# A change to a kernel

A Trainium2 kernel in raw Bass. Each change is traced through the code before it is run; then its result is given, and at the end why.

## The inputs

From the reference program:

~~~python
kernel_name = 'mk_hybrid_d1_jaxref_r4_5c62de'
~~~

The reference program's inputs, by name, type and shape:

~~~text
L0_attn_a_x: float32 [4, 512, 512]
L0_attn_a_gamma: float32 [512]
L0_attn_a_beta: float32 [512]
L0_attn_a_W1: float32 [128, 512]
L0_attn_a_b1: float32 [128]
L0_attn_a_W2: float32 [64, 128]
L0_attn_a_b2: float32 [64]
L0_attn_a_W3: float32 [1, 64]
L0_attn_a_b3: float32 [1]
L0_attn_a_Wqkv: float32 [192, 512]
L0_attn_a_bqkv: float32 [192]
L0_attn_a_Wout: float32 [512, 64]
L0_attn_a_bout: float32 [512]
L0_attn_b_W_attn: float32 [512, 1536]
L0_attn_b_W_proj: float32 [512, 512]
L0_attn_b_lambda_q1: float32 [512]
L0_attn_b_lambda_k1: float32 [512]
L0_attn_b_lambda_q2: float32 [512]
L0_attn_b_lambda_k2: float32 [512]
L0_ffn_w_gate_up: float32 [4096, 512]
L0_ffn_w_down: float32 [512, 2048]
~~~

## The kernel

This version passes the check below. Parts that the changes do not touch are left out, as marked.

~~~python
from collections import Counter
from contextlib import ExitStack
import concourse.bass as bass
from concourse import mybir
ALU = mybir.AluOpType
ACT = mybir.ActivationFunctionType
AX = mybir.AxisListType
F32 = mybir.dt.float32
F32R = mybir.dt.float32r
BF16 = mybir.dt.bfloat16
F16 = mybir.dt.float16
P = 128
B, S, D = 4, 512, 512
NT = S // P
ND = D // P
F1, F2 = 128, 64
TOPK = max(1, int(S * 0.1))
HA, KA = 32, 64
HB, HDB = 16, 16
INTER = 2048
NI = INTER // P
LN_EPS = 1e-5
LAMBDA_INIT = 0.8 - 0.6 * 1.0
MASKED = -1e30
TAKEN = -3e38
SENTINEL = 3e38
KEPT_ABOVE = -2.9e38
PAD = (-TOPK) % 8
HALVES = 6
STACK = 16 * (HALVES + 1)
class Queue:
    def __init__(self, engine):
        self.engine, self.seen = engine, {}
    def wait_ge(self, sem, value):
        if value > self.seen.get(sem.name, 0):
            self.engine.wait_ge(sem, value)
            self.seen[sem.name] = value
class Chain:
    def __init__(self, queue, sem):
        self.queue, self.sem, self.count = queue, sem, 0
    def __call__(self, instruction):
        self.count += 1
        instruction.then_inc(self.sem, 1)
        self.queue.wait_ge(self.sem, self.count)
def numbered(order):
    seen, nth = Counter(), {}
    for step in order:
        seen[step[0]] += 1
        nth[step] = seen[step[0]]
    return nth
class Core:
    pass
def build(nc, d):
    with ExitStack() as ctx:
# ... lines 55 to 57 left out
        k.pool, k.sp = Queue(nc.gpsimd), Queue(nc.sync)
        queues = (k.pe, k.dve, k.act, k.pool, k.sp)
        def signal(name):
            return ctx.enter_context(nc.semaphore(name))
        def sb(mem, name, shape, dt=F32):
            return mem.enter_context(nc.sbuf_tensor(name, shape, dt))
        k.flag, k.sb = signal, sb
        k.ps = ctx.enter_context(nc.psum_tensor("ps", [P, 8, 512], F32))
        k.x = sb(ctx, "x", [P, B * NT, D])
        k.ident = sb(ctx, "ident", [P, P])
# ... lines 68 to 82 left out
        for step in pair_order:
# ... lines 84 to 86 left out
        for queue in queues:
# ... lines 88 to 96 left out
        order = order_of_attention_a()
        k.nth = numbered(order)
        heads_stage = attention_a(k, p, a, heads_mem, k.nth)
        for n, step in enumerate(order):
# ... lines 101 to 108 left out
        for step in order[n:] + later_units():
# ... lines 110 to 113 left out
        for queue in queues:
# ... lines 115 to 117 left out
        for queue in queues:
# ... lines 119 to 123 left out
        for step in first_unit() + later_units():
            for program in ffn_stage:
                program(*step)
        k.sp.wait_ge(stored, 16 * B)
def load_root(k):
    k.act.wait_ge(k.pool_setup, IDENT_READY)
    k.nc.scalar.activation(k.root_unused[:, :], k.ident[:, 0:1], ACT.Sqrt)
def x_statistics(k, tile):
    k.dve_chain(k.nc.vector.bn_stats(k.x_stats[:, tile, :], k.x[:, tile, :]))
    k.dve_chain(k.nc.vector.bn_aggr(k.x_mv[:, tile, :], k.x_stats[:, tile, :]))
def vector_rsqrt(k, var, sd, r0, t, rs):
    k.dve_chain(k.nc.vector.reciprocal(r0, sd))
    k.dve_chain(k.nc.vector.tensor_tensor(t, r0, r0, ALU.mult))
    k.dve_chain(k.nc.vector.scalar_tensor_tensor(t, t, -0.5, var, ALU.mult, ALU.mult))
    k.dve_chain(k.nc.vector.scalar_tensor_tensor(rs, t, 1.5, r0, ALU.add, ALU.mult))
def x_rsqrt(k, var_made, sd_made, n=1, at=slice(0, B * NT)):
    k.nc.vector.tensor_scalar(k.x_var[:, at], k.x_mv[:, at, 1], LN_EPS, None, ALU.add).then_inc(var_made, 1)
    k.dve.wait_ge(var_made, n)
    k.act.wait_ge(var_made, n)
    k.nc.scalar.activation(k.x_sd[:, at], k.x_var[:, at], ACT.Sqrt).then_inc(sd_made, 1)
    k.dve.wait_ge(sd_made, n)
    vector_rsqrt(k, k.x_var[:, at], k.x_sd[:, at], k.x_r0[:, at], k.x_t[:, at], k.x_rs[:, at])
EARLY_ROWS, LATE_ROWS = slice(0, 2 * NT), slice(2 * NT, B * NT)
CHUNK = 16
CHUNKS = B * HA // CHUNK
LEAD, KEYS_AHEAD = 36, 1
FIRST = ("stats_low", "stats_high", "first_var", "first_root", "y_low", "y_high", "y_stats_low", "y_stats_high",
         "second_var", "second_root", "z_low", "z_high", "turn0", "turn1", "turn2", "turn3", "features", "row_sum",
         "largest", "turn_largest", "spread_largest", "scale", "parts", "upper_halves", "row_bias", "lower_halves")
FIRST_LATER = {0: ("x_low",), 1: ("x_high", "qk"), 3: ("values",), 5: ("qk_low",), 7: ("values_out",)}
NEXT = {8: ("stats_low",), 9: ("stats_high",), 10: ("first_var",), 13: ("first_root",), 14: ("y_low",), 15: ("y_high",),
        16: ("y_stats_low",), 17: ("y_stats_high",), 18: ("second_var", "x_low"), 20: ("x_high",),
        21: ("second_root",), 22: ("z_low",), 23: ("z_high",), 24: ("turn0",), 25: ("turn1",), 26: ("turn2",),
        27: ("turn3",), 29: ("features",), 30: ("row_sum",), 33: ("largest",), 34: ("turn_largest",),
        38: ("spread_largest",), 42: ("scale",), 43: ("parts",), 44: ("upper_halves",), 46: ("row_bias",),
        48: ("lower_halves",), 49: ("qk",), 52: ("qk_low",), 53: ("values",), 57: ("values_out",)}
N_PAIR, NG = 20, 6
def order_of_pairs():
    order = [step for part in FIRST for step in (("project", 0, part), ("split_w2",))[:1 + (part == "turn1")]]
# ... lines 163 to 168 left out
            order.append(("pair", tile, r))
# ... lines 170 to 182 left out
                order += [("project", 0, part) for part in FIRST_LATER.get(at, ())]
            if b + 1 < B:
                order += [("project", b + 1, part) for part in NEXT.get(at, ())]
    order += [("layer2", *step) for step in behind] + [("sim", B * NT - 1)]
    return order + rounds
def order_of_attention_a():
    order = [("own_keys", n) for n in range(KEYS_AHEAD)]
    side, weighted, places, last_tile = [], [], [], [("top", B * NT - 1, i) for i in range(8)]
    maxima = iter([(c, h, pair) for c in range(CHUNKS) for h in range(CHUNK) for pair in range(2)])
    def next_maxima():
        for c, h, pair in [at for at in (next(maxima, None),) if at]:
            order.append(("scores", c, h, pair))
            if pair == 0 and CHUNK * c + h + KEYS_AHEAD < CHUNKS * CHUNK:
                order.append(("own_keys", CHUNK * c + h + KEYS_AHEAD))
            if (h, pair) == (CHUNK - 1, 1):
                places.append(("place", c))
    def place():
        while places and ("scores", places[0][1], CHUNK - 1, 1) not in order[-3:]:
            order.append(places.pop(0))
    for i in range(LEAD):
        next_maxima()
        place()
        if i % 2 == 0 and 0 <= i // 2 - 2 < NT:
            order.append(("turn", 0, i // 2 - 2))
        if i == 2 * CHUNK - 4:
            order.append(("values", 0))
    for c in range(CHUNKS - 1):
        b = c // 2
        if c % 2 == 0 and b + 1 < B:
            side += [("turn", b + 1, t) for t in range(NT)]
        for i in range(2 * CHUNK):
            keys, h = divmod(i, CHUNK)
            if h % 2 == 0:
                next_maxima()
            order += [("exp", c, keys, h, 0), ("exp", c, keys, h, 1)]
            place()
            if h % 2:
                next_maxima()
            if weighted and h % 2 == 0:
                order.append(weighted.pop(0))
                if order[-1][1:] == (c - 1, 1, CHUNK // 4 - 1, 1) and c % 2 == 0:
                    side[:0] = finish_steps(b - 1)
            if h % 4 == 3:
                weighted += [("weighted", c, keys, h // 4, j) for j in range(2)]
            if side and i % 2:
                order.append(side.pop(0))
            if c == 0 and i % 4 == 2:
                order.append(last_tile.pop(0))
            if (c % 2, i) == (0, 16) and b + 1 < B:
                order.append(("values", b + 1))
            if (c, i) == (CHUNKS - 2, 4):
                order.append(("early_root",))
    beside = iter(FIRST_ROWS)
    for h in range(CHUNK):
        for keys in range(2):
            order.append(("last_exp", h, keys))
            if weighted:
                order.append(weighted.pop(0))
        order += next(beside, [])
# ... lines 242 to 248 left out
OF_HEADS = ("own_keys", "values", "turn", "scores", "place", "exp", "last_exp", "weighted", "divide", "feature",
            "project_a", "early_root")
def finish_steps(b):
    steps = []
    for t in range(NT + 2):
        if t < NT:
            steps.append(("divide", b, t))
        if 1 <= t <= NT:
            steps.append(("feature", b, t - 1))
        if t >= 2:
            steps.append(("project_a", b, t - 2))
    return steps
# ... lines 261 to 266 left out
    a.qs = sb(mem, "qs", [STACK, B, 2, S], F32R)
# ... lines 268 to 276 left out
    a.own_keys_made, a.v_aug_made, a.mask_turned, a.scores_done, a.exp_in, a.ex_made, a.weighted_done = (
        signal(n) for n in ("own_keys_made", "v_aug_made", "mask_turned", "scores_done", "exp_in", "ex_made",
                            "weighted_done"))
    a.var_made, a.sd_made = signal("ffn1_var_made"), signal("ffn1_sd_made")
    return a
class AllFree:
    def rows(self, queue):
        return
    exp_banks = keys = last_banks = exponentials = all = rows
class Freed:
    def __init__(self, a):
        self.a = a
    def rows(self, queue):
        queue.wait_ge(self.a.own_keys_made, CHUNKS * CHUNK)
        queue.wait_ge(self.a.v_aug_made, 4 * B)
        queue.wait_ge(self.a.mask_turned, NT * B)
        queue.wait_ge(self.a.scores_done, 2 * CHUNK * CHUNKS)
        queue.wait_ge(self.a.exp_in, 4 * CHUNK * (CHUNKS - 1))
    def exp_banks(self, queue):
        queue.wait_ge(self.a.ex_made, 4 * CHUNK * (CHUNKS - 1))
    def keys(self, queue):
        queue.wait_ge(self.a.exp_in, 4 * CHUNK * (CHUNKS - 1) + 2 * CHUNK)
    def last_banks(self, queue):
        queue.wait_ge(self.a.ex_made, 4 * CHUNK * (CHUNKS - 1) + 2 * CHUNK)
    def exponentials(self, queue):
        self.keys(queue)
        queue.wait_ge(self.a.weighted_done, CHUNK * CHUNKS)
    def all(self, queue):
        self.exponentials(queue)
        queue.wait_ge(self.a.x_added, B * NT)
# ... lines 307 to 370 left out
TURNS = ("turn0", "turn1", "turn2", "turn3")
TOP, LEAST = 2.0 ** 14, 1e-12
SIDE_BANKS = (4, 5)
def pairs(k, p, a):
    nc, d, ps, x = k.nc, k.d, k.ps, k.x
    pe, dve, act, pool, sp, chain = k.pe, k.dve, k.act, k.pool, k.sp, k.dve_chain
    x_dram = d["x"].rearrange("b (t p) n -> b p t n", p=P)
    def side(use):
        return SIDE_BANKS[use % 2]
    SIDE_USES = 8
    def side_free(queue, use):
        b, i = divmod(use - 2, SIDE_USES)
        if b < 0:
            return
        if i < 4:
            queue.wait_ge(p.xn_made, ND * b + i + 1)
        elif i == 4:
            queue.wait_ge(p.parts_made, b + 1)
        elif i == 5:
            queue.wait_ge(p.row_bias_made, b + 1)
        elif i == 6:
            queue.wait_ge(p.qk_split, b + 1)
        else:
            queue.wait_ge(p.v_made, b + 1)
    def turn_largest(n, bank):
        pe.wait_ge(p.largest_made, 2 * n + 1)
        nc.tensor.transpose(ps[0:1, bank, 0:P], p.largest[:, 0:1], k.ident[:, :]).then_inc(p.largest_turned, 1)
    def spread_largest(n, bank):
        pe.wait_ge(p.largest_made, 2 * n + 2)
        nc.tensor.matmul(ps[:, bank, P:P + 1], p.ones_row[:, :], p.largest_one[:, :], start=True,
                         stop=True).then_inc(p.largest_spread, 1)
    def largest_of_all(n, bank):
        dve.wait_ge(p.largest_turned, n + 1)
        nc.vector.tensor_reduce(p.largest_one[:, :], ps[0:1, bank, 0:P], AX.X, ALU.max).then_inc(p.largest_made, 1)
    def scale_of_largest(n, bank, scale):
        dve.wait_ge(p.largest_spread, n + 1)
        chain(nc.vector.tensor_scalar(scale[:, 0:1], ps[:, bank, P:P + 1], LEAST, 1.0 / TOP, ALU.max, ALU.mult))
        chain(nc.vector.reciprocal(scale[:, 0:1], scale[:, 0:1]))
        chain(nc.vector.tensor_scalar(scale[:, 1:2], scale[:, 0:1], -1.0, None, ALU.mult))
    def halves(words):
        return words.bitcast(F16).rearrange("p (s two) -> p s two", two=2)
    for t in range(NT):
        queue = nc.scalar if t % 2 else nc.sync
# ... lines 414 to 421 left out
    nc.sync.dma_start(p.b3_all[:, :], d["b3"].partition_broadcast(P)).then_inc(p.small, 16)
    sp.wait_ge(k.pool_setup, W3_ZERO)
    for half in range(2):
        nc.sync.dma_start(p.w3_slide[F2 * half:F2 * half + F2, 30 + half:31 + half], d["w3_t"]).then_inc(p.small, 16)
# ... lines 426 to 431 left out
    nc.sync.dma_start(a.wout_t[KA:KA + 1, :], d["bout"]).then_inc(a.small, 16)
    nc.gpsimd.memset(k.ident[:, :], 0.0).then_inc(k.pool_setup, 1)
    pool.wait_ge(k.pool_setup, 1)
    nc.gpsimd.affine_select(out=k.ident[:, :], in_=k.ident[:, :], compare_op=ALU.not_equal, fill=1.0, base=0,
                            pattern=[[-1, P]], channel_multiplier=1).then_inc(k.pool_setup, 1)
    pool.wait_ge(k.pool_setup, 2)
    nc.gpsimd.tensor_copy(k.ident_bf[:, :], k.ident[:, :]).then_inc(k.pool_setup, 1)
    nc.gpsimd.memset(p.w3_slide[:, :], 0.0).then_inc(k.pool_setup, 1)
    pool.wait_ge(k.pool_setup, 4)
    nc.gpsimd.memset(p.ones_row[:, :], 1.0).then_inc(k.pool_setup, 1)
    pool.wait_ge(k.pool_setup, 5)
    nc.gpsimd.memset(a.qs[96:STACK, :, :, :].bitcast(F32), 0.0).then_inc(k.pool_setup, 1)
    pool.wait_ge(k.pool_setup, 6)
    nc.gpsimd.memset(a.ks[96:STACK, :, :, :], 1.0).then_inc(k.pool_setup, 1)
    def sim_of(tile):
        return a.last_sim[:, :] if tile == B * NT - 1 else p.sim[:, tile % 2, :]
    def best_of(tile):
        return a.last_best[:, :] if tile == B * NT - 1 else p.best[:, :]
# ... lines 450 to 540 left out
    def vector(kind, *at):
# ... lines 542 to 553 left out
        elif kind == "project":
# ... lines 555 to 588 left out
            elif part == "largest":
# ... lines 590 to 594 left out
                nc.vector.tensor_tensor(p.largest[:, 0:1], p.largest[:, 0:1], p.largest[:, 1:2],
                                        ALU.max).then_inc(p.largest_made, 1)
            elif part == "spread_largest":
                largest_of_all(b + 1, side(uses + 5))
# ... lines 599 to 743 left out
    def gpsimd(kind, *at):
        if kind == "sim":
            tile, = at
            sim = sim_of(tile)
            pool.wait_ge(k.pool_setup, STACKS_EDGED)
            pool.wait_ge(a.mask_made, tile - 1)
            nc.gpsimd.memset(sim[:, S:S + PAD], SENTINEL)
            pool.wait_ge(p.sim_copied, tile + 1)
            nc.gpsimd.affine_select(out=sim[:, 0:S], in_=sim[:, 0:S], compare_op=ALU.not_equal, fill=0.0,
                                    base=(tile % NT) * P, pattern=[[-1, S]],
                                    channel_multiplier=1).then_inc(p.sim_made, 1)
    def sync(kind, *at):
        if kind == "project" and at[1] == "qk_low":
            b = at[0]
            sp.wait_ge(p.qk_split, b + 1)
            for u in range(2):
                for t, (q_src, k_src) in enumerate(((p.qk_hi, p.qk_hi), (p.qk_lo, p.qk_hi), (p.qk_hi, p.qk_lo))):
                    for dst, src, first in ((a.qs, q_src, 0), (a.ks, k_src, KA)):
                        at_u = first + 32 * u
                        nc.sync.dma_start(dst[32 * t:32 * t + 32, b, u, :].bitcast(F32),
                                          src[at_u:at_u + 32, :].bitcast(F32)).then_inc(p.stacked[b % 2], 16)
    return tensor, vector, scalar, gpsimd, sync
def attention_a(k, p, a, mem, nth):
    nc, ps, x = k.nc, k.ps, k.x
    pe, dve, act, pool, sp, chain = k.pe, k.dve, k.act, k.pool, k.sp, k.dve_chain
    sb, signal = k.sb, k.flag
    N_EX, N_KEYS = 16, 28
    EXP_BANKS, OUT_BANK, SIDE_BANK = (4, 5), 6, 7
    GROUPS = CHUNK // 4
    first_keys = sb(mem, "first_keys", [STACK, CHUNK, S], F32R)
    maxes = sb(mem, "maxes", [P, 2, NT, CHUNK])
    max_t = sb(mem, "max_t", [CHUNK, S], F32R)
# ... lines 776 to 786 left out
    scores_done, exp_in, ex_made, weighted_done = a.scores_done, a.exp_in, a.ex_made, a.weighted_done
    edges_made, mask_t_made, maxes_made, maxes_turned, max_t_made, ao_t_made = (
        signal(n) for n in ("edges_made", "mask_t_made", "maxes_made", "maxes_turned", "max_t_made", "ao_t_made"))
# ... lines 790 to 792 left out
    in_place = [signal("maxima_even"), signal("maxima_odd")]
    side_bank, side_before, users, last = {}, {}, 0, {}
    for step in nth:
        if step[0] not in ("turn", "place", "divide", "feature", "project_a"):
            continue
        bank = SIDE_BANK
        if step[0] in ("divide", "feature", "project_a") and step[1] == B - 1:
# ... lines 800 to 802 left out
    def side_free(step):
        before = side_before[step]
        if before is None:
            if side_bank[step] != SIDE_BANK:
                pe.wait_ge(ex_made, LAST_EXP)
                pe.wait_ge(k.ffn_flags["turned_by_dve"], 4)
        elif before[0] == "turn":
            pe.wait_ge(mask_t_made, nth[before])
        elif before[0] == "place":
            pe.wait_ge(max_t_made, nth[before])
        elif before[0] == "divide":
            pe.wait_ge(ao_made, nth[before])
        elif before[0] == "feature":
            pe.wait_ge(feat_made, nth[before])
        else:
            pe.wait_ge(a.x_added, nth[before])
    EDGES = GROUPS + 2
    pe.wait_ge(a.small, a.small_all)
    act.wait_ge(a.small, a.small_all)
    LAST_EXP, ROOMS = 4 * CHUNK * (CHUNKS - 1), N_EX + N_KEYS - CHUNK
    def nth_exp(c, keys, h, j):
        return 2 * (CHUNK * (2 * c + keys) + h) + j
    def own_keys(n):
        i = n % N_KEYS
        return first_keys[:, i, :] if i < CHUNK else more_keys[:, i - CHUNK, :]
    def nth_pair(h, keys):
        return LAST_EXP + 2 * h + keys
    def room(h, keys):
        i = (4 * h + 2 * keys + N_EX) % ROOMS
        return key_rooms[0][:, i - N_EX:i - N_EX + 2, :] if i >= N_EX else ex[:, i:i + 2, :]
    def values_of(c, keys, h, j):
        if c == CHUNKS - 1:
            return room(h, keys)[:, j, :]
        return ex[:, nth_exp(c, keys, h, j) % N_EX, :]
    def room_free(h, keys):
        i = 4 * h + 2 * keys
        if i >= ROOMS:
            group, t = divmod(i - ROOMS, 16)
            act.wait_ge(weighted_done, LAST_EXP // 4 + 4 * group + t % 4 + 2)
        elif i >= N_KEYS - CHUNK:
            act.wait_ge(weighted_done, LAST_EXP // 4)
    def tensor(kind, *at):
        step = (kind, *at)
# ... lines 846 to 852 left out
                                        k.ident_bf[:, :])
            s.then_inc(mask_turned, 1)
        elif kind == "scores":
            c, h, pair = at
            b, u, n = c // 2, c % 2, CHUNK * c + h
            pe.wait_ge(own_keys_made, n + 1)
            pe.wait_ge(maxes_made, 2 * n + pair - 1)
            if h == 0:
                pe.wait_ge(a.mask_made, NT * b + NT)
                for t in range(2 * pair, 2 * pair + 2):
                    nc.tensor.matmul(ps[:, t, :], k.ident_bf[:, :], a.mask[:, NT * b + t, :], start=True, stop=True)
            for t in range(2 * pair, 2 * pair + 2):
                s = nc.tensor.matmul(ps[:, t, :], a.qs[:, b, u, t * P:t * P + P], own_keys(n),
                                     start=False, stop=True, skip_group_check=True)
            s.then_inc(scores_done, 1)
        elif kind == "place":
            c, = at
            pe.wait_ge(maxes_made, 2 * CHUNK * (c + 1))
            side_free(step)
            for t in range(NT):
                s = nc.tensor.transpose(ps[0:CHUNK, SIDE_BANK, t * P:t * P + P], maxes[:, c % 2, t, :], k.ident[:, :])
            s.then_inc(maxes_turned, 1)
        elif kind == "exp":
            c, keys, h, j = at
            b, u, n, t, i = c // 2, c % 2, CHUNK * c + h, 2 * keys + j, nth_exp(*at)
            pe.wait_ge(in_place[c % 2], 16 * (c // 2 + 1))
            pe.wait_ge(ex_made, i - 1)
            if h == 0:
                pe.wait_ge(mask_t_made, NT * b + NT)
                nc.tensor.matmul(ps[:, EXP_BANKS[j], :], k.ident_bf[:, :], mask_t[:, b % 2, t, :], start=True,
                                 stop=True)
            nc.tensor.matmul(ps[:, EXP_BANKS[j], :], own_keys(n)[:, t * P:t * P + P], a.qs[:, b, u, :],
                             start=False, stop=True, skip_group_check=True).then_inc(exp_in, 1)
        elif kind == "last_exp":
            h, keys = at
            c, n = CHUNKS - 1, CHUNK * (CHUNKS - 1) + h
            pe.wait_ge(in_place[c % 2], 16 * (c // 2 + 1))
            pe.wait_ge(maxes_made, 2 * CHUNK * CHUNKS)
            if not key_rooms:
                key_mem.close()
                key_rooms.append(sb(mem, "key_rooms", [P, N_KEYS - CHUNK, S]))
            if h == 0:
                pe.wait_ge(mask_t_made, NT * B)
                for t in range(2 * keys, 2 * keys + 2):
                    nc.tensor.matmul(ps[:, t, :], k.ident_bf[:, :], mask_t[:, (B - 1) % 2, t, :], start=True, stop=True)
            else:
                pe.wait_ge(ex_made, nth_pair(h - 1, keys) + 1)
            for t in range(2 * keys, 2 * keys + 2):
                s = nc.tensor.matmul(ps[:, t, :], own_keys(n)[:, t * P:t * P + P], a.qs[:, B - 1, 1, :],
# ... lines 902 to 928 left out
        elif kind == "feature":
            b, t = at
            pe.wait_ge(ao_made, nth["divide", b, t])
            side_free(step)
            nc.tensor.transpose(ps[0:KA, side_bank[step], 0:P], ao[:, t % 2, :, :].rearrange("p h e -> p (h e)"),
                                k.ident[:, :]).then_inc(ao_turned, 1)
        elif kind == "project_a":
            b, t = at
            pe.wait_ge(feat_made, nth["feature", b, t])
            pe.wait_ge(edges_made, EDGES)
            side_free(step)
            nc.tensor.matmul(ps[:, side_bank[step], :], ao_feat[:, t % 2, :], a.wout_t[:, :], start=True,
                             stop=True).then_inc(out_done, 1)
    def vector(kind, *at):
        step = (kind, *at)
        if kind == "early_root":
            dve.wait_ge(a.x_added, 2 * NT)
            x_rsqrt(k, a.var_made, a.sd_made, 1, EARLY_ROWS)
        elif kind == "scores":
            c, h, pair = at
            dve.wait_ge(scores_done, 2 * (CHUNK * c + h) + pair + 1)
            dve.wait_ge(maxes_turned, c - 1)
            nc.vector.tensor_reduce(maxes[:, c % 2, 2 * pair:2 * pair + 2, h], ps[:, 2 * pair:2 * pair + 2, :], AX.X,
                                    ALU.max).then_inc(maxes_made, 1)
            if at == (0, 8, 0):
                nc.vector.memset(ps[:, OUT_BANK, :], 0.0).then_inc(bank_zero, 1)
        elif kind == "divide":
            b, t = at
            sums = ps[:, side_bank[step], 0:2 * P].rearrange("p (u c r) -> p u c r", u=2, r=32)
            parts = sums[:, :, :, 0:3 * GROUPS].rearrange("p u c (g e) -> p u c g e", e=3)
            den = r_den[:, :].rearrange("p (u g c) -> p u c g", u=2, c=4)
            out = ao[:, t % 2, :, :].rearrange("p (u g c) e -> p u c g e", u=2, c=4)
            dve.wait_ge(sums_turned, nth[step])
            dve.wait_ge(ao_made, nth[step] - 1)
            dve.wait_ge(ao_turned, nth[step] - 2)
            chain(nc.vector.reciprocal(den, parts[:, :, :, :, 2]))
            for e in range(2):
                s = nc.vector.tensor_tensor(out[:, :, :, :, e], parts[:, :, :, :, e], den, ALU.mult)
            s.then_inc(ao_made, 1)
        elif kind == "project_a":
            b, t = at
            dve.wait_ge(out_done, nth[step])
            nc.vector.tensor_tensor(x[:, NT * b + t, :], x[:, NT * b + t, :], ps[:, side_bank[step], :],
                                    ALU.add).then_inc(a.x_added, 1)
            dve.wait_ge(a.x_added, nth[step])
            x_statistics(k, NT * b + t)
    def scalar(kind, *at):
        step = (kind, *at)
        if kind == "turn":
            b, t = at
            act.wait_ge(mask_turned, nth[step])
            act.wait_ge(exp_in, nth_exp(2 * (b - 1), 0, 0, 0))
            nc.scalar.activation(mask_t[:, b % 2, t, :], ps[:, SIDE_BANK, 0:S // 2].bitcast(BF16),
                                 ACT.Copy).then_inc(mask_t_made, 1)
        elif kind == "place":
            c, = at
            act.wait_ge(maxes_turned, c + 1)
            if c > 0:
                act.wait_ge(in_place[(c - 1) % 2], 16 * ((c - 1) // 2 + 1))
            nc.scalar.activation(max_t[:, :], ps[0:CHUNK, SIDE_BANK, :], ACT.Copy,
                                 scale=-1.0).then_inc(max_t_made, 1)
        elif kind == "exp":
            c, keys, h, j = at
            i = nth_exp(*at)
            if i >= N_EX:
                act.wait_ge(weighted_done, 2 * ((i - N_EX) // 8) + j + 1)
            act.wait_ge(exp_in, i + 1)
            nc.scalar.activation(ex[:, i % N_EX, :], ps[:, EXP_BANKS[j], :], ACT.Exp,
                                 scale=2.0 ** -0.5).then_inc(ex_made, 1)
        elif kind == "last_exp":
            h, keys = at
            room_free(h, keys)
# ... lines 1001 to 1003 left out
        elif kind == "weighted" and at[1:] == (1, GROUPS - 1, 1):
            c = at[0]
            act.wait_ge(weighted_done, 4 * GROUPS * (c + 1))
            if c >= 3:
                act.wait_ge(sums_turned, nth["divide", (c - 3) // 2, NT - 1])
            nc.scalar.activation(ao_t[:, c % 3, :], ps[:, OUT_BANK, :], ACT.Copy).then_inc(ao_t_made, 1)
        elif kind == "feature":
            b, t = at
            act.wait_ge(ao_turned, nth[step])
            nc.scalar.activation(ao_feat[0:KA, t % 2, :], ps[0:KA, side_bank[step], 0:P],
                                 ACT.Copy).then_inc(feat_made, 1)
    def gpsimd(kind, *at):
        if kind == "values":
# ... lines 1017 to 1037 left out
            if n >= N_KEYS:
                before, h_before = divmod(n - N_KEYS, CHUNK)
                pool.wait_ge(exp_in, nth_exp(before, 1, h_before, 1) + 1)
            nc.gpsimd.tensor_scalar(own_keys(n), a.ks[:, c // 2, c % 2, :], a.own_step[:, h:h + 1], None,
                                    ALU.mult).then_inc(own_keys_made, 1)
            own_keys_so_far[0] = n + 1
    own_keys_so_far = [0]
    def v_aug_so_far(n):
        before = list(nth)[:list(nth).index(("own_keys", n))]
        return 4 * sum(step[0] == "values" for step in before)
    def sync(kind, *at):
        if kind == "place":
            c, = at
            sp.wait_ge(max_t_made, c + 1)
            sp.wait_ge(scores_done, 2 * CHUNK * (c + 1))
            nc.sync.dma_start(a.qs[96:STACK, c // 2, c % 2, :].bitcast(F32),
                              max_t[:, :].bitcast(F32)).then_inc(in_place[c % 2], 16)
    return tensor, vector, scalar, gpsimd, sync
def of_group(values, g):
    if len(values.shape) == 5:
        values = values.rearrange("p w t h e -> p (w t) h e")
    return values.rearrange("p t (u g c) e -> p (t u) g c e", u=2, c=4)[:, :, g]
OC = 2
CHUNKS = NI // OC
PAIRS = B // 2
UNITS_F = PAIRS * NI
A_PLACE = {1: 0, 2: 1, 4: 2, 5: 3, 6: 4, 7: 5, 3: 6}
PRODUCTS = (1, 6, 5, 2, 7, 3, 4)
LAST_PRODUCTS = (1, 5, 6, 3, 7, 2, 4)
OPERANDS = (1, 2, 3, 8, 6, 5, 7, 4)
LOW_BY_POOL = (3, 7)
def plain(s):
    return s % NI == 0
def plain_to(s):
    return s // NI + 1
def products_of(s):
    return (11, 21, 12, 22) if plain(s) else PRODUCTS if s < UNITS_F - 1 else LAST_PRODUCTS
class Since:
    def __init__(self, queue, before):
        self.queue, self.before = queue, before
    def wait_ge(self, sem, value):
        if value > 0:
            self.queue.wait_ge(sem, value + self.before.get(sem.name, 0))
def split(s):
    return [("split", s, part) for part in ((0, 1) if plain(s) else (2, 0, 1))] if s < UNITS_F else []
def load_up(s):
    return [("load_up", s)] if s < UNITS_F else []
def behind(s):
    steps = [("split_down", s)] + [("load_down", s + 2)] * (s + 2 < UNITS_F)
    return steps + [("sums", s + 2)] * (0 < s < UNITS_F - 2 and not plain(s + 2))
FIRST_ROWS = ([("load_up", 0), ("load_down", 0), ("load_up", 1), ("load_down", 1)], [*split(0), *load_up(2), ("norm", 0)],
              *([("turned", 0, f)] for f in range(ND)), [("norm", 1)], *([("turned", 1, f)] for f in range(ND)),
              [("difference", 0, 1)], [("difference", 0, 2)])
FIRST_UNIT = (
# ... lines 1092 to 1096 left out
def first_tail():
    return [("difference", 0, 3), ("operand", 0, 7)] + behind(0)
def first_unit():
    order = [("root", 0), ("load_up", 0), ("load_down", 0), ("load_up", 1), ("load_down", 1)] + split(0) + load_up(2)
    order += [("norm", 0)] + [("turned", 0, f) for f in range(ND)] + [("sums", 1)]
    order += [("operand", 0, 1), ("operand", 0, 2)] + split(1) + load_up(3)
    order += [("norm", 1), ("product", 0, 11)] + [("turned", 1, f) for f in range(ND)] + [("product", 0, 21)]
    order += [("operand", 0, 3), ("operand", 0, 8), ("sums", 2), ("product", 0, 12), ("product", 0, 22)]
    order += [("difference", 0, 1), ("difference", 0, 2), ("operand", 0, 6), ("operand", 0, 5), ("gate_low", 0),
              ("gate_high", 0), ("inner_high", 0)]
    return order + first_tail()
def later_units():
    order, held = [], [[("difference", 0, 4)], [("operand", 0, 4)], [("inner_low", 0), ("low_high", 0), ("low_low", 0)]]
# ... lines 1110 to 1129 left out
        after = {n: [("operand", 1, 8 if n == 4 else n)] if s == NI - 1 else [] for n in (1, 2, 3, 4)}
# ... lines 1131 to 1143 left out
def feed_forward(k, name, stored, mem, freed, var_made, sd_made):
    nc, d, ps, x = k.nc, k.d, k.ps, k.x
    pe, dve, act, pool, sp = (Since(queue, k.ffn_before) for queue in (k.pe, k.dve, k.act, k.pool, k.sp))
    WU = ND * 2 * OC * P
    out_dram = d["out"].rearrange("b (t p) n -> b p t n", p=P)
    def signal(part):
        if part not in k.ffn_flags:
            k.ffn_flags[part] = k.flag(f"ffn_{part}")
        return k.ffn_flags[part]
# ... lines 1153 to 1180 left out
    first = k.sb(mem, name + "_first", [P, 2, S])
# ... lines 1182 to 1188 left out
    def products_before(s):
        return 7 * s - 3 * plain_to(s - 1) if s > 0 else 0
    def products_to(s, n):
        return products_before(s) + products_of(s).index(n) + 1
    def sevens_to(s):
        return s + 1 - plain_to(s)
    def parts_to(s, part):
        before = 3 * s - plain_to(s - 1) if s else 0
        return before + (part + 1 if plain(s) else (2, 0, 1).index(part) + 1)
    def last_part(s):
        return parts_to(s, 1)
    def place(n):
        return 3 if n == 8 else n - 1
    def bank_x(s):
        return ps[:, 3 * (s % 2), :]
    def bank_y(s):
        return ps[:, 3 * (s % 2) + 1, :]
    def bank_z(s):
        return ps[:, 3 * (s % 2) + 2, :]
    def nth_down(c, b, t):
        return 2 * NT * c + NT * (1 - b) + t
    def turn_bank(b, f):
        return (6 if b > 1 else 4) + f % 2
    def hi_of(p, n):
        return 8 * p + OPERANDS.index(n) + 1
    def wait_for_low(queue, p, n):
        of_dve, of_pool = by_queue
        if n in LOW_BY_POOL:
            queue.wait_ge(lo_by_pool, len(of_pool) * p + of_pool.index(n) + 1)
        else:
            queue.wait_ge(lo_by_dve, len(of_dve) * p + of_dve.index(n) + 1)
    def wait_for_turned(queue, b, halves):
        queue.wait_ge(by_act, 2 * b + halves)
        queue.wait_ge(by_dve, 2 * b + halves)
    def operands_made(queue, p):
        queue.wait_ge(operand_hi, 8 * p + 8)
        queue.wait_ge(lo_by_dve, 6 * p + 6)
        queue.wait_ge(lo_by_pool, 2 * p + 2)
    def parts_of(s, part):
        i = s % 2
        tiles = 2 if plain(s) else 1
        at = (slice(0, 2), slice(2, 2 + tiles), slice(3, 7))[part]
        to = [halves[:, i, at].rearrange("p i h n -> p (i h) n") for halves in (a_hi, a_lo)]
        source = (raw_up[:, i, :, 0, :], raw_up[:, i, ND - 2 * tiles:ND, 1, :], sums.rearrange("p i h n -> p (i h) n"))[part]
        return source, *to
# ... lines 1234 to 1308 left out
    def vector(kind, *at):
# ... lines 1310 to 1358 left out
        elif kind == "second_sum":
# ... lines 1360 to 1362 left out
            dve.wait_ge(gate_sum_made, sevens_to(s) - 1)
            nc.vector.tensor_tensor(second[:, :], first[:, s % 2, :], bank_y(s), ALU.add).then_inc(second_made, 1)
        elif kind == "fifth_sum":
            s, = at
            dve.wait_ge(product_done, products_to(s, 5))
            dve.wait_ge(up_high_made, sevens_to(s) - 1)
            nc.vector.tensor_tensor(fifth[:, :], first[:, s % 2, :], bank_z(s), ALU.add).then_inc(fifth_made, 1)
        elif kind == "up_high":
            s, = at
# ... lines 1372 to 1392 left out
        elif kind == "up_low":
# ... lines 1394 to 1396 left out
            dve.wait_ge(in_made, 2 * s)
            nc.vector.tensor_tensor(up_0[:, :], first[:, s % 2, :], bank_y(s), ALU.add).then_inc(up_low_made, 1)
        elif kind == "inner_low":
            s, = at
# ... lines 1401 to 1410 left out
        elif kind in ("low_high", "low_low"):
# ... lines 1412 to 1428 left out
    def scalar(kind, *at):
        if kind == "split":
# ... lines 1431 to 1437 left out
            act.wait_ge(product_done, products_before(s - 1))
            nc.scalar.activation(hi, source, ACT.Copy).then_inc(w_hi_made, 1)
        elif kind == "split_down":
            s, = at
# ... lines 1442 to 1444 left out
            nc.scalar.activation(d_hi[:, s // 2 % 2, s % 2, :], raw_down[:, s % 2, :],
                                 ACT.Copy).then_inc(down_hi_made, 1)
        elif kind == "turned" and at[1] % 2 == 0:
            b, f = at
            freed.rows(act)
            act.wait_ge(z_turned, ND * b + f + 1)
            if b > 1:
                operands_made(act, 0)
            nc.scalar.activation(z_t[:, b % 2, f, :], ps[:, turn_bank(b, f), :], ACT.Copy).then_inc(by_act, 1)
        elif kind == "operand":
            p, n = at
# ... lines 1456 to 1462 left out
            elif p:
                act.wait_ge(product_done, products_to(NI * p - 1, 4 if n == 8 else n))
            nc.scalar.activation(b_hi[:, place(n)], operand_of[n], ACT.Copy).then_inc(operand_hi, 1)
        elif kind == "first_copy":
            s, = at
            act.wait_ge(product_done, products_to(s, 1))
            act.wait_ge(inner_low_made, s - 1)
            nc.scalar.activation(first[:, s % 2, :], bank_x(s), ACT.Copy).then_inc(first_made, 1)
        elif kind == "gate_low":
            s, = at
# ... lines 1473 to 1485 left out
        elif kind in ("inner_high", "inner_low"):
# ... lines 1487 to 1490 left out
            act.wait_ge(down_done, 2 * NT * (s // 2))
            nc.scalar.activation(in_hi[:, b, s % 2, :], inner[:, :], ACT.Copy).then_inc(in_hi_made, 1)
    def gpsimd(kind, *at):
        if kind == "sums":
# ... lines 1495 to 1528 left out
    def sync(kind, *at):
        if kind == "load_up":
            s, = at
            freed.rows(sp)
            c, o = s % NI // OC, s % OC
            if s > 1:
                sp.wait_ge(w_lo_made, last_part(s - 2))
            up = d["w_ffn"][c][:, 0:WU].rearrange("p (f g o n) -> p f g o n", f=ND, g=2, o=OC)
            nc.sync.dma_start(raw_up[:, s % 2], up[:, :, :, o, :]).then_inc(up_loaded[s % 2], 16)
        elif kind == "load_down":
            s, = at
            c, o = s % NI // OC, s % OC
            sp.wait_ge(down_lo_made, s - 1)
            nc.sync.dma_start(raw_down[:, s % 2, :], d["w_ffn"][c][:, WU + o * D:WU + o * D + D]).then_inc(
                down_loaded[s % 2], 16)
        elif kind == "down" and stored and at[0] % CHUNKS == CHUNKS - 1 and at[2] == NT - 1:
            c, b, t = at
            batch = 2 * (c // CHUNKS) + b
            sp.wait_ge(x_added, nth_down(c, b, t) + 1)
            nc.sync.dma_start(out_dram[batch], x[:, NT * batch:NT * batch + NT, :]).then_inc(stored, 16)
    k.ffn_before = ended = {}
# ... lines 1550 to 1560 left out
HU = 4
UNITS_B = HB // HU
UNITS = B * UNITS_B
TILES, LAG = HU * NT, 6
def order_of_attention_b():
    order, side, light, divisions, due, half_done, held = [], [], [], [], [], [], []
    def norms(b):
        return [("norm_b", b, t) for t in range(NT)]
    def turned_steps(b):
        return [("turn_b", b, f) for f in range(ND)] + [("values_b", b, t) for t in range(NT)]
    def divide(n, piece, m):
        order.append(("divide_b", n, piece))
        if n % UNITS_B == UNITS_B - 1 and piece % 2:
            held.append((m + 2, ("project_b", n // UNITS_B, piece // 2)))
# ... lines 1575 to 1581 left out
        step = side.pop(0)
        if step[0] in ("values_b", "product_b", "project_b"):
# ... lines 1584 to 1599 left out
    def query_key_steps(n):
        return [("product_b", n, 0), ("product_b", n, 1), ("send_b", n)]
# ... lines 1602 to 1616 left out
    rows, own, sums = iter(()), iter(()), iter(())
# ... lines 1618 to 1673 left out
def attention_b(k):
    nc, d, ps, x = k.nc, k.d, k.ps, k.x
    pe, dve, act, pool, sp, chain = k.pe, k.dve, k.act, k.pool, k.sp, k.dve_chain
    signal = k.flag
    ROWS, N_EX, N_OUT, SCALE = 97, 10, UNITS_B + 1, HDB ** -0.5
    O1_BANKS, O2_BANKS, SUM_BANK, SIDE = (0, 1, 2), (3, 4), 5, (6, 7)
    LAST_BANKS = O1_BANKS + O2_BANKS[:1]
    order = order_of_attention_b()
    nth = numbered(order)
# ... lines 1683 to 1686 left out
    qk_done, hi_made, lo_made, max_in, max_made, maxes_turned, max_t_made = (
        signal(n) for n in ("qkb_done", "hi_made", "lo_made", "max_in", "max_made", "maxes_turned_b", "max_t_made_b"))
    exp_in, ex_made, ex_added, ex_added_last, weighted_done, out_sums, sums_done, sums_made = (
        signal(n) for n in ("exp_in_b", "ex_made_b", "ex_added", "ex_added_last", "weighted_done_b", "out_sums",
                            "sums_done", "sums_made"))
# ... lines 1692 to 1695 left out
    in_place = [signal("maxima_b_even"), signal("maxima_b_odd")]
    var_made, sd_made = signal("attn_b_var_made"), signal("attn_b_sd_made")
    side_bank, side_before, last = {}, {}, {}
    for step in order:
        if step[0] in ("turn_b", "place_b", "sums_b") or (
                step[0] in ("values_b", "product_b", "project_b") and step[3] == 0):
# ... lines 1702 to 1706 left out
    def side_free(key):
        before = side_before[key]
        if before is None:
            return
        if before[0] == "turn_b":
            pe.wait_ge(zt_made, nth[before])
        elif before[0] == "values_b":
            pe.wait_ge(vb_made, NT * before[1] + before[2] + 1)
        elif before[0] == "product_b":
            pe.wait_ge(lo_made, 2 * before[1] + before[2] + 1)
        elif before[0] == "place_b":
            pe.wait_ge(max_t_made, before[1] + 1)
        elif before[0] == "sums_b":
            pe.wait_ge(sums_made, before[1] + 1)
        else:
            pe.wait_ge(x_added, NT * before[1] + before[2] + 1)
    with ExitStack() as mem:
# ... lines 1724 to 1738 left out
        maxes = sb(mem, "maxes_b", [P, 2, HU, NT])
        max_t = sb(mem, "max_t_b", [HU, 2, S], F32R)
# ... lines 1741 to 1747 left out
        halves = nc.dram_tensor("halves", (2, 2, P, 2, S), F32).ap()
# ... lines 1749 to 1758 left out
        def tile_at(n, t, g):
            return TILES * n + HU * t + g
        def ex_free(i):
            n, j = divmod(i - N_EX, TILES)
            t, g = divmod(j, HU)
            if n < 0:
                return
            act.wait_ge(weighted_done, NT * n + t + 1)
            if n < UNITS - 1:
                act.wait_ge(ex_added, (TILES - HU) * n + HU * max(t - 1, 0) + g + 1)
            elif g < HU // 2:
                act.wait_ge(ex_added_last, HU // 2 * max(t - 1, 0) + g + 1)
            else:
                act.wait_ge(ex_added, (TILES - HU) * n + HU // 2 * (max(t - 1, 0) - 1) + g + 1)
        def add_exponentials(queue, engine, done, n, t, g, heads, before):
            i = tile_at(n, t, g)
            queue.wait_ge(ex_made, i + 1)
            if t == 1:
                queue.wait_ge(sums_done, n)
            if t == 0:
                return
            if t > 1:
                queue.wait_ge(done, before + heads * (t - 2) + g % heads + 1)
            first = ex[:, tile_at(n, 0, g) % N_EX, :] if t == 1 else ex_sum[:, g, :]
            engine.tensor_tensor(ex_sum[:, g, :], first, ex[:, i % N_EX, :], ALU.add).then_inc(done, 1)
        def tensor(kind, *at):
            step = (kind, *at)
# ... lines 1786 to 1830 left out
            elif kind == "place_b":
# ... lines 1832 to 1834 left out
                for t in range(NT):
                    s = nc.tensor.transpose(ps[0:HU, side_bank[step], t * P:t * P + P], maxes[:, n % 2, :, t],
                                            k.ident[:, :])
                s.then_inc(maxes_turned, 1)
            elif kind == "exp_b":
                n, t, g = at
                i = tile_at(n, t, g)
                pe.wait_ge(in_place[n % 2], 16 * HU * (n // 2 + 1))
                pe.wait_ge(ex_made, i + 1 - len(O2_BANKS))
                nc.tensor.matmul(ps[:, O2_BANKS[i % 2], :], k_stack[:, n % 3, g, t * P:t * P + P],
# ... lines 1845 to 1896 left out
        def vector(kind, *at):
# ... lines 1898 to 1924 left out
            elif kind == "max_b":
                n, j = at
                g, t = divmod(j, NT)
                i = TILES * n + j
                dve.wait_ge(maxes_turned, n - 1)
                dve.wait_ge(max_in, i + 1)
                nc.vector.tensor_reduce(maxes[:, n % 2, g, t:t + 1], ps[:, O1_BANKS[i % 3], :], AX.X,
# ... lines 1932 to 2010 left out
        def gpsimd(kind, *at):
            if kind == "exp_b" and (at[0] < UNITS - 1 or at[2] >= HU // 2):
                n = at[0]
                add_exponentials(pool, nc.gpsimd, ex_added, *at, HU if n < UNITS - 1 else HU // 2, (TILES - HU) * n)
        def sync(kind, *at):
            if kind == "send_b":
                n, = at
                w = n % 3
                sp.wait_ge(lo_made, 2 * n + 2)
                sp.wait_ge(exp_in, TILES * (n - 2))
                sp.wait_ge(ones_made, 2)
                for half, part in enumerate((hi, lo)):
                    nc.sync.dma_start(halves[n % 2, half], part[:, :, :].bitcast(F32)).then_inc(halves_sent[n % 2], 16)
                sp.wait_ge(halves_sent[n % 2], 16 * 2 * (n // 2 + 1))
                for r, (q_half, k_half) in enumerate(((0, 0), (1, 0), (0, 1))):
                    for stack, half, i in ((q_stack, q_half, 0), (k_stack, k_half, 1)):
                        nc.sync.dma_start(stack[32 * r:32 * r + 32, w, :, :].bitcast(F32),
                                          halves[n % 2, half, :, i, :].rearrange("(g p) s -> p g s",
                                                                                 g=HU)).then_inc(stacked[w], 16)
            elif kind == "load_projection":
                nc.sync.dma_start(w_proj[:, :, :], d["wb_proj"]).then_inc(proj_weights, 16)
        for step in order:
# ... lines 2033 to 2037 left out
    def of(name):
        return np.asarray(inputs["L0_" + name])
    def feature_major(w):
        return w.T.reshape(ND, P, -1).transpose(1, 0, 2)
# ... lines 2042 to 2073 left out
def kernel(**inputs):
    import concourse.bacc as bacc
    from concourse.bass_utils import run_bass_kernel_spmd
    arrays = {"in_" + name: v for name, v in layout(inputs).items()}
    nc = bacc.Bacc("TRN2", target_bir_lowering=False, num_devices=1)
    d = {name[3:]: nc.dram_tensor(name, v.shape, mybir.dt.from_np(v.dtype), kind="ExternalInput").ap()
         for name, v in arrays.items()}
    d["out"] = nc.dram_tensor("out", (B, S, D), F32, kind="ExternalOutput").ap()
    build(nc, d)
    return run_bass_kernel_spmd(nc, [arrays], core_ids=[0]).results[0]["out"]
~~~

## The check

Each version is built for the chip and then run in the instruction-level simulator with its race detector on. The run must end, and the outputs must be finite and agree with the reference within bounds. A version can fail by a data race, a semaphore race, a deadlock, NaN or inf, wrong values, a read of memory that it has not written, or a refusal by the build. The simulator fills memory that was never written with NaN and refuses most reads of bytes that still belong to an earlier tile. The race detector takes semaphore waits and drains, with what follows from them, as order. Queue order serves between TensorE's matmuls and transposes, except in the row-tile case below; on another engine it does not order a compute instruction's write after an earlier compute instruction's read, whatever the distance. It also counts as data races, when nothing orders them, two engines on one PSUM bank and 32-partition quadrant, reads included; two matmuls from different row tiles of one tiling mode into one bank and quadrant; and two Pool instructions in which different Q7 cores both read or both write the same 16 partitions, the cores being counted from each operand's start partition. A wait on an engine's compute instruction covers its earlier compute instructions. Most reads of SBUF or PSUM bytes last written under another tensor's name are refused, padding included.

## Change 1, to the kernel above

~~~diff
--- before.py
+++ after.py
@@ -146,7 +146,8 @@
 EARLY_ROWS, LATE_ROWS = slice(0, 2 * NT), slice(2 * NT, B * NT)
 CHUNK = 16
 CHUNKS = B * HA // CHUNK
-LEAD, KEYS_AHEAD = 36, 1
+LEAD, KEYS_AHEAD = 24, 1
+FIRST_PLACES = ((0, 8), (8, 13), (13, 16))
 FIRST = ("stats_low", "stats_high", "first_var", "first_root", "y_low", "y_high", "y_stats_low", "y_stats_high",
          "second_var", "second_root", "z_low", "z_high", "turn0", "turn1", "turn2", "turn3", "features", "row_sum",
          "largest", "turn_largest", "spread_largest", "scale", "parts", "upper_halves", "row_bias", "lower_halves")
@@ -192,19 +193,20 @@
     def next_maxima():
         for c, h, pair in [at for at in (next(maxima, None),) if at]:
             order.append(("scores", c, h, pair))
+            places.extend(("place", 0, *part) for part in FIRST_PLACES[:-1] if (c, h, pair) == (0, part[1] - 1, 1))
             if pair == 0 and CHUNK * c + h + KEYS_AHEAD < CHUNKS * CHUNK:
                 order.append(("own_keys", CHUNK * c + h + KEYS_AHEAD))
             if (h, pair) == (CHUNK - 1, 1):
-                places.append(("place", c))
+                places.append(("place", c, *(FIRST_PLACES[-1] if c == 0 else (0, CHUNK))))
     def place():
-        while places and ("scores", places[0][1], CHUNK - 1, 1) not in order[-3:]:
+        while places and ("scores", places[0][1], places[0][3] - 1, 1) not in order[-3:]:
             order.append(places.pop(0))
     for i in range(LEAD):
         next_maxima()
         place()
         if i % 2 == 0 and 0 <= i // 2 - 2 < NT:
             order.append(("turn", 0, i // 2 - 2))
-        if i == 2 * CHUNK - 4:
+        if i == CHUNK:
             order.append(("values", 0))
     for c in range(CHUNKS - 1):
         b = c // 2
@@ -218,6 +220,8 @@
             place()
             if h % 2:
                 next_maxima()
+            if c == 0 and i % 8 in (2, 5, 7):
+                next_maxima()
             if weighted and h % 2 == 0:
                 order.append(weighted.pop(0))
                 if order[-1][1:] == (c - 1, 1, CHUNK // 4 - 1, 1) and c % 2 == 0:
@@ -226,7 +230,7 @@
                 weighted += [("weighted", c, keys, h // 4, j) for j in range(2)]
             if side and i % 2:
                 order.append(side.pop(0))
-            if c == 0 and i % 4 == 2:
+            if c in (1, 2) and i % 8 == 2:
                 order.append(last_tile.pop(0))
             if (c % 2, i) == (0, 16) and b + 1 < B:
                 order.append(("values", b + 1))
@@ -820,6 +824,15 @@
     pe.wait_ge(a.small, a.small_all)
     act.wait_ge(a.small, a.small_all)
     LAST_EXP, ROOMS = 4 * CHUNK * (CHUNKS - 1), N_EX + N_KEYS - CHUNK
+    places = [step for step in nth if step[0] == "place"]
+    placed = {step: 16 * sum(before[1] % 2 == step[1] % 2 for before in places[:i + 1]) for i, step in enumerate(places)}
+    def place_of(c, h):
+        return next(step for step in places if step[1] == c and step[2] <= h < step[3])
+    def maxima_placed(c, h):
+        step = place_of(c, h)
+        return in_place[c % 2], placed[step]
+    def maxima_turned(c):
+        return max([nth[step] for step in places if step[1] == c], default=0)
     def nth_exp(c, keys, h, j):
         return 2 * (CHUNK * (2 * c + keys) + h) + j
     def own_keys(n):
@@ -862,31 +875,33 @@
                 for t in range(2 * pair, 2 * pair + 2):
                     nc.tensor.matmul(ps[:, t, :], k.ident_bf[:, :], a.mask[:, NT * b + t, :], start=True, stop=True)
             for t in range(2 * pair, 2 * pair + 2):
-                s = nc.tensor.matmul(ps[:, t, :], a.qs[:, b, u, t * P:t * P + P], own_keys(n),
+                s = nc.tensor.matmul(ps[:, t, :], a.qs[0:96, b, u, t * P:t * P + P], own_keys(n)[0:96, :],
                                      start=False, stop=True, skip_group_check=True)
             s.then_inc(scores_done, 1)
         elif kind == "place":
-            c, = at
-            pe.wait_ge(maxes_made, 2 * CHUNK * (c + 1))
+            c, first, end = at
+            pe.wait_ge(maxes_made, 2 * CHUNK * c + 2 * end)
             side_free(step)
             for t in range(NT):
-                s = nc.tensor.transpose(ps[0:CHUNK, SIDE_BANK, t * P:t * P + P], maxes[:, c % 2, t, :], k.ident[:, :])
+                s = nc.tensor.transpose(ps[0:end - first, SIDE_BANK, t * P:t * P + P], maxes[:, c % 2, t, first:end],
+                                        k.ident[:, :])
             s.then_inc(maxes_turned, 1)
         elif kind == "exp":
             c, keys, h, j = at
             b, u, n, t, i = c // 2, c % 2, CHUNK * c + h, 2 * keys + j, nth_exp(*at)
-            pe.wait_ge(in_place[c % 2], 16 * (c // 2 + 1))
+            pe.wait_ge(*maxima_placed(c, h))
             pe.wait_ge(ex_made, i - 1)
             if h == 0:
                 pe.wait_ge(mask_t_made, NT * b + NT)
                 nc.tensor.matmul(ps[:, EXP_BANKS[j], :], k.ident_bf[:, :], mask_t[:, b % 2, t, :], start=True,
                                  stop=True)
-            nc.tensor.matmul(ps[:, EXP_BANKS[j], :], own_keys(n)[:, t * P:t * P + P], a.qs[:, b, u, :],
+            rows = 96 + place_of(c, h)[3]
+            nc.tensor.matmul(ps[:, EXP_BANKS[j], :], own_keys(n)[0:rows, t * P:t * P + P], a.qs[0:rows, b, u, :],
                              start=False, stop=True, skip_group_check=True).then_inc(exp_in, 1)
         elif kind == "last_exp":
             h, keys = at
             c, n = CHUNKS - 1, CHUNK * (CHUNKS - 1) + h
-            pe.wait_ge(in_place[c % 2], 16 * (c // 2 + 1))
+            pe.wait_ge(*maxima_placed(c, h))
             pe.wait_ge(maxes_made, 2 * CHUNK * CHUNKS)
             if not key_rooms:
                 key_mem.close()
@@ -947,7 +962,7 @@
         elif kind == "scores":
             c, h, pair = at
             dve.wait_ge(scores_done, 2 * (CHUNK * c + h) + pair + 1)
-            dve.wait_ge(maxes_turned, c - 1)
+            dve.wait_ge(maxes_turned, maxima_turned(c - 2))
             nc.vector.tensor_reduce(maxes[:, c % 2, 2 * pair:2 * pair + 2, h], ps[:, 2 * pair:2 * pair + 2, :], AX.X,
                                     ALU.max).then_inc(maxes_made, 1)
             if at == (0, 8, 0):
@@ -981,11 +996,12 @@
             nc.scalar.activation(mask_t[:, b % 2, t, :], ps[:, SIDE_BANK, 0:S // 2].bitcast(BF16),
                                  ACT.Copy).then_inc(mask_t_made, 1)
         elif kind == "place":
-            c, = at
-            act.wait_ge(maxes_turned, c + 1)
-            if c > 0:
-                act.wait_ge(in_place[(c - 1) % 2], 16 * ((c - 1) // 2 + 1))
-            nc.scalar.activation(max_t[:, :], ps[0:CHUNK, SIDE_BANK, :], ACT.Copy,
+            c, first, end = at
+            act.wait_ge(maxes_turned, nth[step])
+            if nth[step] > 1:
+                before = places[nth[step] - 2]
+                act.wait_ge(in_place[before[1] % 2], placed[before])
+            nc.scalar.activation(max_t[0:end - first, :], ps[0:end - first, SIDE_BANK, :], ACT.Copy,
                                  scale=-1.0).then_inc(max_t_made, 1)
         elif kind == "exp":
             c, keys, h, j = at
@@ -1047,11 +1063,10 @@
         return 4 * sum(step[0] == "values" for step in before)
     def sync(kind, *at):
         if kind == "place":
-            c, = at
-            sp.wait_ge(max_t_made, c + 1)
-            sp.wait_ge(scores_done, 2 * CHUNK * (c + 1))
-            nc.sync.dma_start(a.qs[96:STACK, c // 2, c % 2, :].bitcast(F32),
-                              max_t[:, :].bitcast(F32)).then_inc(in_place[c % 2], 16)
+            c, first, end = at
+            sp.wait_ge(max_t_made, nth[kind, c, first, end])
+            nc.sync.dma_start(a.qs[96 + first:96 + end, c // 2, c % 2, :].bitcast(F32),
+                              max_t[0:end - first, :].bitcast(F32)).then_inc(in_place[c % 2], 16)
     return tensor, vector, scalar, gpsimd, sync
 def of_group(values, g):
     if len(values.shape) == 5:
~~~

### Trace

1. The diff, hunk by hunk.
 - `LEAD` goes from 36 to 24; `FIRST_PLACES` is new.
 - Order: `place` steps become 4-tuples, chunk 0 gets three of them, and `values 0` moves to i=16.
 - Order: extra `next_maxima` calls for c=0 at i%8 in (2,5,7).
 - Order: `top` steps of the last tile move to c=1,2.
 - Helpers `places`, `placed`, `place_of`, `maxima_placed`, `maxima_turned`.
 - PE: scores contract over rows 0:96; place transposes `first:end`; exp contracts over 96+end rows with new `in_place` waits; last_exp has a new wait.
 - DVE: scores wait on `maxes_turned`.
 - ACT: place writes `max_t[0:end-first]`.
 - SP: place DMA into rows 96+first:96+end, without its `scores_done` wait.

2. Number of maxima steps. Old: 36 in the lead, plus one per i over 32 trips, which is 68 after c=0. New: 24 + 32 + 3*4 = 68. The state entering c=1 is the same, so later chunks keep their distances.

3. Are the three places ordered before the exps that need them?
 - Scores (0,7,1) is the 16th maximum, at lead i=15. At i=16 the last three entries are (7,1), (8,0) and own_keys 9, so place is held. At i=17 they are (8,0), own_keys 9, (8,1), and `("place",0,0,8)` is appended. Exp h=0 comes after the lead.
 - Scores (0,12,1) is number 26. The lead ends at 24, i=0 gives 25 and i=1 gives 26. The place goes in at i=2, after scores (13,0), own_keys 14 and two exps. Exp h=8 is at i=8.
 - i=2 yields 27 and 28, i=3 29, i=4 30, i=5 31 and 32. Scores (0,15,1) is 32, so place (13,16) goes in at i=6 or soon after. Exp h=13 is at i=13.
 PE never waits for a DMA whose transpose stands behind it.

4. Can own_keys deadlock? Key 28 waits for `nth_exp(0,1,0,1)+1` = 34 exp_in, reached on PE at i=16. Scores (1,12,0) needs key 28 and is maximum 57. At the end of i=15 there are 24+22 = 46, and at the end of i=23 there are 57, so it is issued around i=23, after i=16. Key 32: scores is number 65, near i=29, and needs the exp of head 4 in keys 1, i=20. The margin shrinks later only to what step 2 gives for c=1, which is unchanged.

5. Semaphore values of `in_place`. `places` keeps the order of `nth`: (0,0,8), (0,8,13), (0,13,16), then c=1 and so on. `placed` gives 16, 32, 48 for chunk 0, 16 for chunk 1, 64 for chunk 2, 32 for chunk 3. The Trainium skill's DMA page warns that two DMAs in flight on one semaphore can satisfy a wait early. Does that happen here? ACT's place n waits `in_place[...] >= placed[before]` before it writes `max_t` and raises `max_t_made`; SP waits `max_t_made >= nth`. Hence DMA 2 is issued only after DMA 1 counted all 16, and exp's wait for 16 can be met only by DMA 1. The same wait guards the rewrite of `max_t` against the DMA's read.

6. Values. Scores previously contracted rows 96:112 of `qs`, set to 0.0 before the placement, so dropping them changes nothing. Exp h<8 contracts 104 rows, 8..12 use 109, 13..15 use 112. For head h the row carrying its maximum is 96+h if `own_step` selects it; that tile's contents are in left-out lines, but the old mapping placed head h's maximum at row 96+h and the new DMA keeps it: source row h-first goes to 96+first+(h-first). Rows 96 up to end are all placed by then, as `placed` is cumulative. From chunk 1 the range is 0:16 with 112 rows.

7. Removed wait `scores_done >= 32*(c+1)` on SP. It protected reads of rows 96:112 by scores. Those reads are now `a.qs[0:96...]`, so the DMA's rows are disjoint. Exp h=0..7 reads 0:104 while DMA 2 writes 104:109 and DMA 3 writes 109:112; disjoint partitions. Is the Pool memset of `qs[96:STACK]` still before the DMA? Chain: Pool waits its setup, own_keys_made, PE scores, DVE maxes_made, PE transpose, ACT, SP. Ordered. Own keys being rewritten is covered as well: exp_in of a head follows its placed maximum, which follows its scores.

8. `maxes`. Transpose 1 waits `maxes_made >= 16`, which covers heads 0..7 with both pairs; transposes 2 and 3 wait 26 and 32. Meanwhile DVE writes column h>=8 with `[..., 2*pair:2*pair+2, h]`, while PE reads `first:end` in one t. The bytes interleave but never meet. Reuse of slot 0: c=2 waits `maxima_turned(0)` = 3, the third transpose; c=3 waits 4. For c=0 and 1 the default is 0, and the slot has no earlier reader. Scores (2,0) is number 65, after all three places in PE order.

9. Side bank. `place` on PE calls `side_free(step)`, and a following user waits `max_t_made >= nth[before]`, which counts place activations singly (1,2,3,4...). ACT waits `maxes_turned >= nth[step]` and reads `ps[0:end-first]`, exactly the rows the transposes wrote (8, 5, 3). All start at partition 0, fp32 in, a legal PSUM read; no unwritten row is read. The assignment of `side_before` is partly left out, but it runs over `nth` in order.

10. Row tiles: K=96, 104, 109 and 128 into the same banks all start at partition 0, so they share one row position; a K below 128 that needs more than 64 rows cannot be a smaller tile at another start. The mask matmul (K=128) and the scores accumulate in queue order.

11. `top` of tile 15. It runs at i=2,10,18,26 of c=1 and c=2: eight pops, the list's length. The users are `turn 3,t`, queued at c=4, and scores with b=3, maximum 193 on. After c=2 the count is 132. Hence `mask_made` reaches 16 in time. Its body is left out; `last_sim` and `last_best` belong to `a`.

12. `values 0` at i=16 precedes every weighted step; `v_aug_so_far` recomputes from the order. The Pool body is left out. `bank_zero` comes from scores (0,8,0), number 17, still in the lead. Early wait for mask_t: the four turns stand at i=4..10, before exp.

13. Weighing. No step met a fault. The riskiest new access is the DMA into rows 104:112 of `qs` while scores and exp of chunk 0 run; `a.qs[0:96, ...]` and `rows = 96 + place_of(c, h)[3]` keep them apart, and ACT's wait on `placed[before]` orders the DMAs. Residual risk lies in left-out lines and the interleaved columns of `maxes`. The forecast is a pass.

Verdict before the run: it passes the check (chance of passing: 83 in 100).

### Result

The version passed the check. It also gave the right result on a Trainium2 chip.

## Why change 1 passed

A near version failed with a data race:

~~~text
RaceCondition: Single-core race (core 0)
WRITE(qs) without proper synchronization with prior op READ(qs) which is PE instruction #12564, but this WRITE is only synchronized with PE instructions through #12560. The current op is SDMA packets on HWDGE queue of SP (qSPDynamicHW) engines 0,1,2,3,4 (#71 on engine 0).
Prior Instruction I-21201 :  PE Matmult wait:S[ex_made]>=6 out=[dt.float32@ps_set+2560:[[4096, 128], [1, 512]]] in=[dt.float32r@qs_set:[[4096, 112], [1, 512]], dt.float32r@first_keys_set+1664:[[8192, 112], [1, 128]]] start_tensor_calc=False stop_tensor_calc=True tile_size=(128, 128) tile_position=(0, 0)  update:S[exp_in]++1
[cut]
~~~

From that version to this one:

~~~diff
--- before.py
+++ after.py
@@ -827,6 +827,8 @@
     places = [step for step in nth if step[0] == "place"]
     placed = {step: 16 * sum(before[1] % 2 == step[1] % 2 for before in places[:i + 1]) for i, step in enumerate(places)}
+    def place_of(c, h):
+        return next(step for step in places if step[1] == c and step[2] <= h < step[3])
     def maxima_placed(c, h):
-        step = next(step for step in places if step[1] == c and step[2] <= h < step[3])
+        step = place_of(c, h)
         return in_place[c % 2], placed[step]
     def maxima_turned(c):
@@ -894,5 +896,6 @@
                 nc.tensor.matmul(ps[:, EXP_BANKS[j], :], k.ident_bf[:, :], mask_t[:, b % 2, t, :], start=True,
                                  stop=True)
-            nc.tensor.matmul(ps[:, EXP_BANKS[j], :], own_keys(n)[:, t * P:t * P + P], a.qs[:, b, u, :],
+            rows = 96 + place_of(c, h)[3]
+            nc.tensor.matmul(ps[:, EXP_BANKS[j], :], own_keys(n)[0:rows, t * P:t * P + P], a.qs[0:rows, b, u, :],
                              start=False, stop=True, skip_group_check=True).then_inc(exp_in, 1)
         elif kind == "last_exp":
~~~

The change places chunk 0's maxima in three DMAs, and exps start after the first. While heads 0 to 7 run, the DMA for `("place", 0, 8, 13)` writes `qs` rows 104 to 108. Its transposes stand on PE behind the exps of heads 0 to 2, so its waits cover those, but no wait orders it after the exps from head 3 on. Disjoint rows protect it: `rows = 96 + place_of(c, h)[3]` makes heads 0 to 7 read rows 0:104 and heads 8 to 12 rows 0:109. The third DMA writes 109:112. Every read of a placed row follows its DMA through `pe.wait_ge(*maxima_placed(c, h))`.

The near version contracted all of `a.qs[:, b, u, :]`. Its message names a PE matmul reading 112 rows of `qs`, waiting for `ex_made` 6, with keys at offset 1664 = 3*512 + 128. That is `("exp", 0, 0, 3, 1)`: index 7, so the wait is `i - 1` = 6. The writer ran on engines 0 to 4. Five engines fit five rows, so it is likely the DMA of 104:109; the message does not print its rows. Queue waits reached PE only through #12560, before the read at #12564.

Scores are cut to `a.qs[0:96, ...]` in the same way, so dropping SP's `scores_done` wait leaves no overlap. The deciding rule, that a write needs proper synchronization with an earlier read of the same bytes, comes from the message; the row ranges come from the code.

The trace in hindsight. The forecast was right. Step 7 decided it: it set the 0:104 reads against writes to 104:109 and 109:112, the pair on which the near version raced.

Step 3 is false in "At i=17 they are (8,0), own_keys 9, (8,1)": `("values", 0)` is appended at i=16, so the last three are own_keys 9, values 0 and (8,1). The place is still appended there. Step 10's list "K=96, 104, 109 and 128" leaves out the 112 rows of heads 13 to 15. The other counts hold on recount.

Steps 6, 9, 11 and 12 rested partly on left-out lines (`own_step`, `side_before`, `top`, Pool's values). The pass settles the doubts about these and the interleaved `maxes` columns for the simulator; the chip run gave right values.

To carry over. When one DMA into an operand is split so that matmuls start after the first piece, check that each matmul's partition range stops at the rows already placed, even if the later rows do not affect the value.
